# A change to a kernel

A Trainium2 kernel in raw Bass. Each change is traced through the code before it is run; then its result is given, and at the end why.

## The inputs

From the reference program:

~~~python
kernel_name = 'mk_gnn_preln_d1_gnn_r32_5bd920'
_drawn_inputs = setup_inputs
def setup_inputs(seed: int=0):
    np.random.seed(seed)
    _w = jnp.asarray
    def _rec_inputs():
        import jax
        import jax.numpy as jnp
        _gk = jax.random.key(seed)
        x = -0.0005121 + 1.001 * jax.random.normal(jax.random.fold_in(_gk, 1), (3125, 64), jnp.float32)
        _s = jax.random.randint(jax.random.fold_in(_gk, 2), (25000,), 0, 3125, jnp.int32)
        _d = jax.random.randint(jax.random.fold_in(_gk, 3), (25000,), 0, 3125, jnp.int32)
        _loop = jnp.arange(3125, dtype=jnp.int32)
        src = jnp.concatenate([_s, _d, _loop])
        dst = jnp.concatenate([_d, _s, _loop])
        _o = jnp.argsort(dst, stable=True)
        src = src[_o]
        dst = dst[_o]
        edge_attr_3 = 0.000669165 + 0.999965 * jax.random.normal(jax.random.fold_in(_gk, 11), (53125, 3), jnp.float32)
        return (x, src, dst, edge_attr_3)
    x, src, dst, edge_attr_3 = _rec_inputs()
    def _L0_gnn_setup():
        import jax, jax.numpy as jnp
        import numpy as np
        N_NODES = 50000
        N_EDGES = 25000
        IN_NF = 64
        HID_NF = 64
        OUT_NF = 64
        def _linear_init(key, fan_in, fan_out):
            kw, kb = jax.random.split(key)
            bound = 1.0 / np.sqrt(fan_in)
            W = jax.random.uniform(kw, (fan_in, fan_out), jnp.float32, -bound, bound)
            b = jax.random.uniform(kb, (fan_out,), jnp.float32, -bound, bound)
            return (W, b)
        key = jax.random.key(seed)
        ks = jax.random.split(key, 9)
        h = jax.random.normal(ks[0], (N_NODES, IN_NF), jnp.float32)
        edges_index = jax.random.randint(ks[1], (2, N_EDGES), 0, N_NODES, jnp.int64)
        coord_diff = jax.random.normal(ks[2], (N_EDGES, 3), jnp.float32)
        We1, be1 = _linear_init(ks[3], 2 * IN_NF + 1, HID_NF)
        We2, be2 = _linear_init(ks[4], HID_NF, HID_NF)
        Wa, ba = _linear_init(ks[5], HID_NF, 1)
        Wn1, bn1 = _linear_init(ks[6], HID_NF + IN_NF, HID_NF)
        Wn2, bn2 = _linear_init(ks[7], HID_NF, OUT_NF)
        return {'h': h, 'edges_index': edges_index, 'coord_diff': coord_diff, 'We1': We1, 'be1': be1, 'We2': We2, 'be2': be2, 'Wa': Wa, 'ba': ba, 'Wn1': Wn1, 'bn1': bn1, 'Wn2': Wn2, 'bn2': bn2}
    _L0_gnn_all = _L0_gnn_setup()
    _L0_gnn_in = {k: v for k, v in _L0_gnn_all.items() if k in ('We1', 'be1', 'We2', 'be2', 'Wa', 'ba', 'Wn1', 'bn1', 'Wn2', 'bn2')}
    del _L0_gnn_all
    return {'x': x, 'src': src, 'dst': dst, 'edge_attr_3': edge_attr_3, 'L0_gnn_We1': _L0_gnn_in['We1'], 'L0_gnn_be1': _L0_gnn_in['be1'], 'L0_gnn_We2': _L0_gnn_in['We2'], 'L0_gnn_be2': _L0_gnn_in['be2'], 'L0_gnn_Wa': _L0_gnn_in['Wa'], 'L0_gnn_ba': _L0_gnn_in['ba'], 'L0_gnn_Wn1': _L0_gnn_in['Wn1'], 'L0_gnn_bn1': _L0_gnn_in['bn1'], 'L0_gnn_Wn2': _L0_gnn_in['Wn2'], 'L0_gnn_bn2': _L0_gnn_in['bn2']}
def setup_inputs(seed=0):
    import zlib
    import numpy as np
    out = dict(_drawn_inputs(seed))
    spreads = {}
    factors = {'edge_attr_3': 200.0,
     'L0_gnn_be1': 200.0,
     'L0_gnn_Wa': 8.0,
     'L0_gnn_bn1': 3.535,
     'L0_gnn_be2': 47.144,
     'L0_gnn_We1': 8.0}
    for name, (base, spread) in spreads.items():
        noise = np.random.default_rng([zlib.crc32(name.encode()), seed]).standard_normal(out[name].shape)
        drawn = base * np.exp(spread * noise) if base else spread * noise
        out[name] = jnp.asarray(drawn.astype(out[name].dtype))
    for name, factor in factors.items():
        out[name] = (out[name] * factor).astype(out[name].dtype)
    return out
~~~

## The kernel

This version passes the check below. Parts that the changes do not touch are left out, as marked.

~~~python
import concourse.bass as bass
from concourse import mybir
from contextlib import ExitStack
import math
def graph_layer(nc, x, src, dst, edge_attr, We1, be1, We2, be2, Wa, ba, Wn1, bn1, Wn2, bn2, out):
    f32 = mybir.dt.float32
    i32 = mybir.dt.int32
    u32 = mybir.dt.uint32
    i16 = mybir.dt.int16
    bf16 = mybir.dt.bfloat16
    ALU = mybir.AluOpType
    ACT = mybir.ActivationFunctionType
    AX = mybir.AxisListType
    NODES, F = x.shape
    EDGES = src.shape[0]
    P = 128
    TILES = 4
    CH = TILES * P
    CHUNKS = -(-EDGES // CH)
    FULL = EDGES // CH
    REST = EDGES - FULL * CH
    SLOTS = 8
# ... lines 23 to 25 left out
    NP = 125
    NB = NODES // NP
    SPARE = 3136
    ROWS = SPARE + P
    ACCS = 2
    PER_ACC = TILES // ACCS
    EPS = 1e-5
    GROUP = 4
    GROUPS = [range(g, min(g + GROUP, NB)) for g in range(0, NB, GROUP)]
    PARTS = 3
    PF = PARTS * F
# ... lines 37 to 45 stand in the diff
    shares = [[(i, max(lo, i * NB) - i * NB, min(hi, (i + 1) * NB) - i * NB) for i in range(len(DENSE))
               if max(lo, i * NB) < min(hi, (i + 1) * NB)] for lo, hi in zip(cuts, cuts[1:])]
    SHARE = max(hi - lo for lo, hi in zip(cuts, cuts[1:]))
# ... lines 49 to 56 left out
    with ctx:
        def sb(name, shape, dt=f32):
            return ctx.enter_context(nc.sbuf_tensor(name, shape, dt))
        def pb(name, shape):
            return ctx.enter_context(nc.psum_tensor(name, shape, f32))
        def sem(name):
            return ctx.enter_context(nc.semaphore(name))
# ... lines 64 to 72 left out
        ident = sb("ident", [P, P])
# ... lines 74 to 77 left out
        limit = sb("limit", [P, 1])
        channel = sb("channel", [P, 1])
# ... lines 80 to 89 stand in the diff
        w_radial9 = sb("w_radial9", [PARTS * PARTS, F], bf16)
# ... lines 91 to 103 stand in the diff
        arena = sb("arena", [P, 5888])
        free = [0]
        def part(columns, dt=f32):
            at = free[0]
            free[0] += columns
            v = arena[0:CHUNKS, at:at + columns]
# ... lines 110 to 120 left out
        half = SHARE * CH // 2
# ... lines 122 to 148 left out
        logit = [sb(f"logit{d}", [P, TILES]) for d in range(2)]
        att = [sb(f"att{d}", [P, TILES]) for d in range(2)]
# ... lines 151 to 174 stand in the diff
        dve_seq = sem("dve_seq")
        rows_made = sem("rows_made")
        rows_out = sem("rows_out")
        radial_out = sem("radial_out")
        cols_in_psum = sem("cols_in_psum")
        cols_taken = sem("cols_taken")
# ... lines 181 to 188 stand in the diff
        h_made = sem("h_made")
        hT_in_psum = sem("hT_in_psum")
        hT_taken = sem("hT_taken")
# ... lines 192 to 194 left out
        mid_made = sem("mid_made")
        parts_made = sem("parts_made")
# ... lines 197 to 237 left out
        scattered = [sem(f"scattered{k}") for k in range(ACCS)]
        aggs_in = [sem(f"aggs_in{k}") for k in range(2)]
# ... lines 240 to 242 left out
        aggT_taken = sem("aggT_taken")
# ... lines 244 to 246 left out
        y_made = sem("y_made")
        result_made = sem("result_made")
# ... lines 249 to 255 stand in the diff
            with engine.Fori(1, ROUNDS - 1) as n:
                for s in range(SLOTS):
                    step(n, s, SLOTS, SLOTS)
            for s in range(SLOTS):
# ... lines 260 to 265 stand in the diff
            for table, parts, done in ((a_table, a_parts, a_out), (b_table, b_parts, b_out)):
                engine.dma_start(table[0:NODES, :].rearrange("(p b) f -> p b f", b=NB)[:, own, :],
                                 parts[0:NP, own, :, :].rearrange("p b k f -> p b (k f)")).then_inc(done, 16)
        def ahead(n, s, steps):
# ... lines 270 to 276 left out
        def _(sp):
            sp.wait_ge(padded, 2)
            for flat, tile, done in ((dst, dst_i, edges_in), (src, src_i, edges_in)):
# ... lines 280 to 282 left out
                sp.dma_start(tile[FULL:CHUNKS, 0:REST],
                             flat[FULL * CH:EDGES].rearrange("(c e) -> c e", c=1)).then_inc(done, 16)
            sp.wait_ge(attr_padded, 1)
            v = edge_attr[0:FULL * CH, :].rearrange("(c e) k -> c e k", e=CH)
            sp.dma_start(attr[0:SPLIT, :, :], v[0:SPLIT, :, :]).then_inc(attr_in, 16)
# ... lines 288 to 293 stand in the diff
                             zeros_bf[0:F // 2, 0:(ROWS - NODES) * PF // (F // 2)]).then_inc(table_pads, 16)
            sp.wait_ge(rows_made, 2)
            sp.dma_start(dst_rows[:, :], dst_h[:, :]).then_inc(rows_out, 16)
            sp.dma_start(src_rows[:, :], src_h[:, :]).then_inc(rows_out, 16)
            def store_radial():
                sp.wait_ge(rows_made, 3)
                sp.wait_ge(parts_made, 2 * len(GROUPS))
                v = radial_rows.rearrange("c (i j) e -> c i j e", j=PARTS)
                for j in range(PARTS):
                    sp.dma_start(v[:, :, j, :], radial3[:, :, :]).then_inc(radial_out, 16)
            def broadcast(rows, c, n):
                return rows[bass.ds(c, 1), :].to_broadcast([n, CH])
# ... lines 306 to 308 left out
            def load_window(c, s):
                first = sp.value_load(dst[bass.ds(c * CH, 1)].rearrange("(a b) -> a b", a=1),
                                      min_val=0, max_val=NODES - 1)
                sp.dma_start(window[s].rearrange("p k f -> p (k f)"),
                             b_table[bass.ds(first, WIN), :]).then_inc(win_in[s], 16)
# ... lines 314 to 326 left out
            for i in range(PARTS):
                sp.dma_start(w_radial9[PARTS * i:PARTS * (i + 1), :], w_radial_rows[:, :]).then_inc(w_rows_in, 16)
            store_tables(sp, 0, EARLY)
            store_radial()
            sp.wait_ge(radial_out, 16 * PARTS)
# ... lines 332 to 335 left out
            with sp.Fori(0, ROUNDS - 1) as n:
                for s in range(SLOTS):
                    c = n * SLOTS + s
                    for i, slot in enumerate(DENSE):
# ... lines 340 to 342 left out
                    sp.wait_ge(z1_made, c + 1)
# ... lines 344 to 359 stand in the diff
        def _(pool):
            nc.gpsimd.memset(ones[:, :], 1.0).then_inc(ones_made, 1)
            pool.wait_ge(ones_made, 1)
            nc.gpsimd.affine_select(out=ident[:, :], in_=ones[:, :], compare_op=ALU.is_equal, fill=0.0,
# ... lines 364 to 369 left out
            nc.gpsimd.tensor_copy(ident_bf[:, :], ident[:, :]).then_inc(consts, 1)
# ... lines 371 to 374 left out
            nc.gpsimd.tensor_tensor(attr2, attr, attr, ALU.mult).then_inc(squares_made, 1)
            pool.wait_ge(squares_made, 1)
            nc.gpsimd.tensor_tensor(radial, attr2[:, :, 0], attr2[:, :, 1], ALU.add).then_inc(squares_made, 1)
            pool.wait_ge(squares_made, 2)
            nc.gpsimd.tensor_tensor(radial, radial, attr2[:, :, 2], ALU.add).then_inc(radial_made, 1)
# ... lines 380 to 404 left out
            def step(n, s, before, after):
# ... lines 406 to 410 left out
                for j in range(TILES):
# ... lines 412 to 416 left out
                    if before or j >= ACCS:
                        pool.wait_ge(scattered[j % ACCS], after_scatters(c) + 16 * (j // ACCS))
                    met()
                    nc.gpsimd.indirect_dma_start(
# ... lines 421 to 423 left out
                        compute_op=ALU.add).then_inc(scattered[j % ACCS], 16)
# ... lines 425 to 428 left out
            pool.wait_ge(zeroed, 16 * ACCS)
            chunk_rounds(pool, step)
        @block.scalar
# ... lines 432 to 451 stand in the diff
            nc.scalar.activation(weight[:, :], weight[:, :], ACT.Exp).then_inc(weight_made, 1)
            act.wait_ge(std_made, 1)
            nc.scalar.activation(table_loaded[:, :], stat[:, 2, 0:1], ACT.Sigmoid)
            act.wait_ge(zeros_made, 1)
            for k in range(ACCS):
# ... lines 457 to 466 stand in the diff
                for t, parts in enumerate((a_parts, b_parts)):
                    last = nc.scalar.copy(parts[0:NP, blocks[0]:blocks[-1] + 1, 1, :],
                                          ab_left[g % 2][:, 0:len(blocks), t, :])
                last.then_inc(mid_made, 1)
            take_hT(0)
            for g, blocks in enumerate(GROUPS):
                if g + 1 < len(GROUPS):
                    take_hT(g + 1)
                act.wait_ge(ab_in_psum, g + 1)
                v = ab_psum(g)
                for t, parts in enumerate((a_parts, b_parts)):
                    last = nc.scalar.copy(parts[0:NP, blocks[0]:blocks[-1] + 1, 0, :], v[:, :, t, :])
                last.then_inc(hi_made, 1)
                if g:
                    mid(g - 1)
                if g == 2:
                    act.wait_ge(radial_made, 1)
                    nc.scalar.copy(radial3[:, 0, :], radial).then_inc(radial_hi, 1)
                if g == 4:
                    act.wait_ge(radial_left, 1)
                    nc.scalar.copy(radial3[:, 1, :], attr2[:, :, 0]).then_inc(radial_mid, 1)
            mid(len(GROUPS) - 1)
            store_tables(act, EARLY, len(GROUPS))
            act.wait_ge(weights_in, LOADED_W)
            def dense_copy(n, i):
                act.wait_ge(dense_used, parts_until(n, DENSE[i]) + 1)
                for j in range(0, TILES, 2):
                    last = nc.scalar.copy(gath[DENSE[i]][:, j * PF:(j + 2) * PF], zt[j // 2][:, 0:2 * PF])
                last.then_inc(dense_copied, 1)
# ... lines 496 to 498 left out
            def sigmoid1(c, s):
                act.wait_ge(z1_made, c + 1)
                nc.scalar.activation(sig1[s % 2][:, :], z1[s % 2][0:F, :], ACT.Sigmoid,
                                     bias=be1_col[:, :]).then_inc(sig1_made, 1)
            sigmoid1(0, 0)
            def copy_sums(n, s, reused):
# ... lines 505 to 509 left out
                nc.scalar.copy(summed[s].rearrange("p t f -> p (t f)"), zs[s % 2][:, 0:TILES * (F + 1)]).then_inc(sum_copied, 1)
            def step(n, s, before, after):
# ... lines 512 to 516 left out
                nc.scalar.activation(sig2[d][:, :, :].rearrange("p t f -> p (t f)"), z2[d][:, 0:TILES * F],
                                     ACT.Sigmoid).then_inc(sig2_made, 1)
# ... lines 519 to 523 left out
                nc.scalar.activation(att[d][:, :], logit[d][:, :], ACT.Sigmoid,
                                     bias=ba_col[:, :]).then_inc(att_made, 1)
                act.wait_ge(att_made, c + 1)
                for j in range(TILES):
                    last = nc.scalar.mul(message[d][:, j, 0:F], e2[d][:, j, :], att[d][:, j:j + 1])
                last.then_inc(message_made, 1)
# ... lines 530 to 545 stand in the diff
            seq = [0]
            def link(ins):
                seq[0] += 1
                ins.then_inc(dve_seq, 1)
                dve.wait_ge(dve_seq, seq[0])
            nc.vector.memset(src_i[SPLIT:CHUNKS, :], NODES).then_inc(padded, 1)
# ... lines 552 to 557 stand in the diff
            nc.vector.tensor_scalar(weight[:, :], channel[:, :], -math.log(EDGE_BASE), (P // 2 - 1) * math.log(EDGE_BASE),
                                    ALU.mult, ALU.add).then_inc(weight_made, 1)
# ... lines 560 to 574 stand in the diff
            link(nc.vector.reciprocal(stat[:, 3, :], stat[:, 2, :]))
            link(nc.vector.tensor_tensor(stat[:, 4, :], stat[:, 3, :], stat[:, 3, :], ALU.mult))
            link(nc.vector.tensor_tensor(stat[:, 4, :], stat[:, 4, :], stat[:, 1, :], ALU.mult))
            link(nc.vector.tensor_scalar(stat[:, 4, :], stat[:, 4, :], -0.5, 1.5, ALU.mult, ALU.add))
            link(nc.vector.tensor_tensor(stat[:, 5, :], stat[:, 4, :], stat[:, 3, :], ALU.mult))
            for g, blocks in enumerate(GROUPS):
                own = slice(blocks[0], blocks[-1] + 1)
                nc.vector.scalar_tensor_tensor(
                    h[:, own, :], xc[:, own, :], 0.0,
                    stat[:, 5, own].rearrange("p (b a) -> p b a", a=1).to_broadcast([NP, len(blocks), F]),
                    ALU.max, ALU.mult).then_inc(h_made, 1)
# ... lines 586 to 602 left out
            def radial_stage(g):
                if g == 3:
                    dve.wait_ge(radial_hi, 1)
                    nc.vector.tensor_tensor(attr2[:, :, 0], radial, radial3[:, 0, :],
                                            ALU.subtract).then_inc(radial_left, 1)
                if g == 5:
                    dve.wait_ge(radial_mid, 1)
                    nc.vector.tensor_tensor(radial3[:, 2, :], attr2[:, :, 0], radial3[:, 1, :],
                                            ALU.subtract).then_inc(rows_made, 1)
# ... lines 612 to 615 left out
            def edge_columns():
                dve.wait_ge(spread_in_psum, 1)
                link(nc.vector.tensor_reduce(worst[:, :], z1[0][:, CHUNKS:2 * CHUNKS], axis=AX.X, op=ALU.max))
                link(nc.vector.tensor_scalar(fits[:, :], worst[:, :], (WIN - 1) / 2.0, None, ALU.is_le))
                nc.vector.tensor_copy(fits_i[0:1, 0:1], fits[0:1, 0:1]).then_inc(windows_known, 1)
                link(nc.vector.tensor_scalar(win_row[:, :], z1[0][:, 0:CHUNKS], channel[:, 0:1], 1.0, ALU.add, ALU.add))
                nc.vector.tensor_scalar(win_row[:, :], win_row[:, :], fits[:, 0:1], 1.0, ALU.mult,
                                        ALU.subtract).then_inc(windows_known, 1)
                for t, cols in enumerate((src_cols, dst_cols)):
                    dve.wait_ge(cols_in_psum, t + 1)
                    link(nc.vector.tensor_copy(cols[:, :, :].rearrange("p c t -> p t c"),
                                               z2[t][:, 0:TILES * CHUNKS].rearrange("p (t c) -> p t c", t=TILES)))
                for c in range(2):
                    gather_indices(c, c)
            def low(g):
                blocks = GROUPS[g]
                dve.wait_ge(mid_made, g + 1)
                for t, parts in enumerate((a_parts, b_parts)):
                    own = parts[0:NP, blocks[0]:blocks[-1] + 1, :, :]
                    nc.vector.tensor_tensor(own[:, :, 2, :], ab_left[g % 2][:, 0:len(blocks), t, :], own[:, :, 1, :],
                                            ALU.subtract).then_inc(parts_made, 1)
            for g, blocks in enumerate(GROUPS):
                dve.wait_ge(hi_made, g + 1)
                if g >= 2:
                    dve.wait_ge(parts_made, 2 * (g - 1))
                for t, parts in enumerate((a_parts, b_parts)):
                    last = nc.vector.tensor_tensor(ab_left[g % 2][:, 0:len(blocks), t, :], ab_psum(g)[:, :, t, :],
                                                   parts[0:NP, blocks[0]:blocks[-1] + 1, 0, :], ALU.subtract)
                last.then_inc(left_made, 1)
                if g:
                    low(g - 1)
                radial_stage(g)
            low(len(GROUPS) - 1)
            edge_columns()
            dve.wait_ge(weights_in, LOADED_W)
            dve.wait_ge(windows_known, 2)
            def dense_one_hots(n, w):
                at = 0
                for i, lo, hi in shares[w]:
                    if lo == 0:
                        dve.wait_ge(dense_in[i], 16 * (n + 1))
                    for b in range(lo, hi):
                        last = nc.vector.tensor_scalar(dense_onehot[w % 2][:, at, :], dense_src[i][:, :],
                                                       node_of[0:NP, b:b + 1], None, ALU.is_equal)
                        at += 1
                last.then_inc(dense_made, 1)
# ... lines 662 to 701 left out
            def step(n, s, before, after):
# ... lines 703 to 705 left out
                for j in range(TILES):
                    last = nc.vector.tensor_scalar(same[d][:, j, :], src_bc[s][:, j * P:(j + 1) * P],
# ... lines 708 to 712 left out
                nc.vector.tensor_tensor(e2[d][:, :, :].rearrange("p t f -> p (t f)"), z2[d][:, 0:TILES * F],
                                        sig2[d][:, :, :].rearrange("p t f -> p (t f)"), ALU.mult).then_inc(e2_made, 1)
                dve.wait_ge(e2_made, c + 1)
                nc.vector.tensor_tensor(ewa[d][:, :, :], e2[d][:, :, :],
                                        wa[:, :].rearrange("p (t f) -> p t f", t=1).to_broadcast([P, TILES, F]),
                                        ALU.mult).then_inc(ewa_made, 1)
# ... lines 719 to 721 left out
                nc.vector.tensor_reduce(logit[d][:, :], ewa[d][:, :, :], axis=AX.X, op=ALU.add).then_inc(logit_made, 1)
# ... lines 723 to 729 left out
            chunk_rounds(dve, step)
            scatter_rows(ROUNDS - 1, SLOTS - 1)
# ... lines 732 to 759 stand in the diff
                pe.wait_ge(diag_made, 1)
                nc.tensor.matmul(z1[0][:, 0:2 * CHUNKS], ones[0:CHUNKS, :],
                                 diag[:, :, :].rearrange("p a c -> p (a c)"), start=True, stop=True).then_inc(spread_in_psum, 1)
                pe.wait_ge(floats_made, 2)
                for t, rows in enumerate((src_f, dst_f)):
                    for j in range(TILES):
                        last = nc.tensor.matmul(z2[t][:, j * CHUNKS:(j + 1) * CHUNKS], rows[:, j * P:(j + 1) * P],
                                                ident[0:CHUNKS, 0:CHUNKS], start=True, stop=True)
                    last.then_inc(cols_in_psum, 1)
            pe.wait_ge(consts, 4)
            def h_transposed(g):
# ... lines 771 to 782 stand in the diff
                pe.wait_ge(hT_taken, g + 1)
                if g >= 2:
# ... lines 785 to 791 stand in the diff
            pe.wait_ge(windows_known, 2)
            pe.wait_ge(parts_made, 2 * len(GROUPS))
            pe.wait_ge(w_rows_in, 16 * PARTS)
            all_fit = pe.value_load(fits_i[0:1, 0:1], min_val=0, max_val=1)
            def dense_products(n, w, part, opening=False):
                if part == len(shares[w]):
                    return
                i, lo, hi = shares[w][part]
                at = sum(end - start for _, start, end in shares[w][:part])
# ... lines 801 to 808 left out
                for b in range(lo, hi):
                    for j in range(TILES):
                        last = nc.tensor.matmul(zt[j // 2][:, j % 2 * PF:(j % 2 + 1) * PF],
# ... lines 812 to 814 left out
                last.then_inc(dense_used, 1)
# ... lines 816 to 819 left out
            def first_layer(n, s):
# ... lines 821 to 838 left out
                for j in range(TILES):
                    for k in range(PARTS):
                        last = picked(s, gath[s], j, k)
                last.then_inc(z1_made, 1)
# ... lines 843 to 848 stand in the diff
                c = n * SLOTS + s
# ... lines 850 to 852 left out
                for j in range(TILES):
                    last = nc.tensor.matmul(zs[d][:, j * (F + 1):(j + 1) * (F + 1)], same[d][:, j, :],
                                            message[d][:, j, :], start=True, stop=True)
                last.then_inc(sum_made, 1)
            def step(n, s, before, after):
# ... lines 858 to 860 left out
                for j in range(TILES):
                    last = nc.tensor.matmul(z2[d][:, j * F:(j + 1) * F], e1[d][:, j * P:(j + 1) * P], we2[:, :],
                                            start=True, stop=True)
                last.then_inc(z2_made, 1)
# ... lines 865 to 872 left out
            chunk_rounds(pe, step)
# ... lines 874 to 905 stand in the diff
    import numpy as _np
# ... lines 907 to 919 left out
~~~

## The check

Each version is built for the chip and then run in the instruction-level simulator with its race detector on. The run must end, and the outputs must be finite and agree with the reference within bounds. A version can fail by a data race, a semaphore race, a deadlock, NaN or inf, wrong values, a read of memory that it has not written, or a refusal by the build. The simulator fills memory that was never written with NaN and refuses most reads of bytes that still belong to an earlier tile.

## Change 1, to the kernel above

~~~diff
--- before.py
+++ after.py
@@ -37,9 +37,11 @@
     DENSE = [2, 5, 7]
     DENSE_LEAD = 2
     EDGE_BASE = 3.0
+    PAIRS = -(-NB // 2)
+    NODE_PAIRS = [range(q, min(q + 4, PAIRS)) for q in range(0, PAIRS, 4)]
     EARLY = 4
-    X_HALVES = [slice(0, NB // 2), slice(NB // 2, NB)]
     SPLIT = 96
+    FINAL_HALVES = [slice(0, 16), slice(16, NB)]
     assert NP * NB == NODES and ROUNDS * SLOTS == CHUNKS and CHUNKS <= P and FULL == CHUNKS - 1
     assert NODES + WIN <= ROWS and NODES < SPARE and (ROWS * F) % P == 0
     cuts = [len(DENSE) * NB * w // SLOTS for w in range(SLOTS + 1)]
@@ -80,10 +82,10 @@
         node_of = sb("node_of", [P, NB])
         zeros = sb("zeros", [P, ROWS * F // P])
         zeros_bf = zeros.bitcast(bf16)
-        we1ab = sb("we1ab", [F, 2 * F])
+        we1ab = sb("we1ab", [2 * F, 2 * F])
         we2 = sb("we2", [F + 1, F])
-        wn1 = sb("wn1", [2 * F, F])
-        wn2 = sb("wn2", [F, F])
+        wn1 = sb("wn1", [2 * F, 2, 2 * F])
+        wn2 = sb("wn2", [2 * F, 2 * F])
         bn2_all = sb("bn2_all", [NP, F])
         w_radial = sb("w_radial", [1, 2, F])
         w_radial3 = sb("w_radial3", [1, PARTS, F], bf16)
@@ -91,13 +93,12 @@
         wa = sb("wa", [P, F])
         ba_col = sb("ba_col", [P, 1])
         be1_col = sb("be1_col", [F, 1])
-        bn1_col = sb("bn1_col", [F, 1])
+        bn1_col = sb("bn1_col", [2 * F, 1])
         xs = sb("xs", [NP, NB, F])
         xc = sb("xc", [NP, NB, F])
-        h = sb("h", [NP, NB, F])
+        h = sb("h", [NP, 2 * PAIRS, F])
         stat = sb("stat", [NP, 6, NB])
-        nodesT = sb("nodesT", [2 * F, NB * NP])
-        hT = nodesT[0:F, :]
+        hT = sb("hT", [2 * F, PAIRS * NP])
         a_parts = sb("a_parts", [P, NB, PARTS, F], bf16)
         b_parts = sb("b_parts", [P, NB, PARTS, F], bf16)
         ab_left = [sb(f"ab_left{g}", [NP, GROUP, 2, F]) for g in range(2)]
@@ -151,24 +152,28 @@
         same = [sb(f"same{d}", [P, TILES, P]) for d in range(2)]
         message = [sb(f"message{d}", [P, TILES, F + 1]) for d in range(2)]
         shift = [sb(f"shift{d}", [P, TILES]) for d in range(2)]
-        aggs = [v[0:NP, :, :, :].rearrange("p b k f -> p (b k f)").bitcast(f32)[:, 0:NB * F]
+        aggs = [v[0:NP, :, :, :].rearrange("p b k f -> p (b k f)").bitcast(f32)[:, 0:2 * PAIRS * F]
                 .rearrange("p (b f) -> p b f", f=F) for v in (a_parts, b_parts)]
-        sig3 = arena[0:F, 0:NB * NP]
-        final = sb("final", [P, NB * NP])
-        n1 = final[0:F, :]
+        aggT = sb("aggT", [2 * F, PAIRS * NP])
+        sig3 = arena[:, 0:PAIRS * NP]
+        final = sb("final", [P, SLOTS * TILES * PF // 2])
+        n1 = final[:, 0:PAIRS * NP]
         gath_b = [final[:, s * TILES * PF // 2:(s + 1) * TILES * PF // 2].bitcast(bf16) for s in range(SLOTS)]
         result = xc
         z1 = [pb(f"z1_{d}", [P, 512]) for d in range(2)]
         z2 = [pb(f"z2_{d}", [P, 512]) for d in range(2)]
         zs = [pb(f"zs_{d}", [P, 512]) for d in range(2)]
         zt = [pb(f"zt_{d}", [P, 512]) for d in range(2)]
-        NODE_BANKS = [*z1, *z2, *zs, *zt]
+        NODE_BANKS = [*z1, *z2]
+        Y_BANKS = [*zs, *zt]
         padded = sem("padded")
         attr_padded = sem("attr_padded")
         ones_made = sem("ones_made")
         zeros_made = sem("zeros_made")
         edges_in = sem("edges_in")
         attr_in = sem("attr_in")
+        weights_zeroed = sem("weights_zeroed")
+        we1_in = sem("we1_in")
         weights_in = sem("weights_in")
         x_in = sem("x_in")
         consts = sem("consts")
@@ -181,8 +186,6 @@
         diag_made = sem("diag_made")
         spread_in_psum = sem("spread_in_psum")
         windows_known = sem("windows_known")
-        xc_made = sem("xc_made")
-        squares_in_h = sem("squares_in_h")
         floats_made = sem("floats_made")
         var_made = sem("var_made")
         std_made = sem("std_made")
@@ -249,7 +252,7 @@
         result_out = sem("result_out")
         def after_scatters(c):
             return 16 * PER_ACC * c
-        LOADED_W = 16 * 11
+        LOADED_W = 16 * 14
         def chunk_rounds(engine, step):
             for s in range(SLOTS):
                 step(0, s, s, SLOTS)
@@ -260,6 +263,8 @@
                 step(ROUNDS - 1, s, SLOTS, SLOTS - 1 - s)
         def ab_psum(g):
             return zt[g % 2][0:NP, 0:len(GROUPS[g]) * 2 * F].rearrange("p (b t f) -> p b t f", t=2, f=F)
+        def pairs(g):
+            return range(GROUPS[g][0] // 2, GROUPS[g][-1] // 2 + 1)
         def store_tables(engine, first, end):
             engine.wait_ge(parts_made, 2 * end)
             own = slice(GROUPS[first][0], GROUPS[end - 1][-1] + 1)
@@ -288,6 +293,19 @@
             sp.dma_start(attr[SPLIT:FULL, :, :], v[SPLIT:FULL, :, :]).then_inc(attr_in, 16)
             sp.dma_start(attr[FULL:CHUNKS, 0:REST, :],
                          edge_attr[FULL * CH:EDGES, :].rearrange("(c e) k -> c e k", c=1)).then_inc(attr_in, 16)
+            sp.wait_ge(weights_zeroed, 2)
+            sp.dma_start(we2[0:F, :], We2[:, :]).then_inc(weights_in, 16)
+            sp.dma_start(we2[F:F + 1, :], be2.rearrange("(a f) -> a f", a=1)).then_inc(weights_in, 16)
+            for k in range(2):
+                own = slice(k * F, (k + 1) * F)
+                for half in range(2):
+                    sp.dma_start(wn1[own, half, own], Wn1[half * F:(half + 1) * F, :]).then_inc(weights_in, 16)
+                sp.dma_start(wn2[own, own], Wn2[:, :]).then_inc(weights_in, 16)
+                sp.dma_start(bn1_col[own, :], bn1.rearrange("(f a) -> f a", a=1)).then_inc(weights_in, 16)
+            sp.dma_start(bn2_all[:, :], bn2.rearrange("(a f) -> a f", a=1).to_broadcast([NP, F])).then_inc(weights_in, 16)
+            sp.dma_start(wa[:, :], Wa.rearrange("f a -> a f").to_broadcast([P, F])).then_inc(weights_in, 16)
+            sp.dma_start(ba_col[:, :], ba.rearrange("(a f) -> a f", a=1).to_broadcast([P, 1])).then_inc(weights_in, 16)
+            sp.dma_start(be1_col[:, :], be1.rearrange("(f a) -> f a", a=1)).then_inc(weights_in, 16)
             sp.wait_ge(zeros_made, 1)
             for table in (a_table, b_table):
                 sp.dma_start(table[NODES:ROWS, :].rearrange("r f -> (r f)").rearrange("(p q) -> p q", p=F // 2),
@@ -344,16 +362,13 @@
                     sp.wait_ge(same_made, c + 1)
                     load_rows(c + SLOTS, s)
                     load_window(c + SLOTS, s)
-            halves = [(0, EARLY), (EARLY, len(GROUPS))]
-            for half, (first, end) in enumerate(halves):
-                own = slice(GROUPS[first][0], GROUPS[end - 1][-1] + 1)
+            for half, own in enumerate(FINAL_HALVES):
                 for k in range(ACCS):
                     sp.wait_ge(scattered[k], after_scatters(CHUNKS))
                     sp.dma_start(aggs[k][:, own, :], acc[k][0:NODES, :].rearrange("(p b) f -> p b f", b=NB)[:, own, :]
                                  ).then_inc(aggs_in[half], 16)
-            for first, end in halves:
-                own = slice(GROUPS[first][0], GROUPS[end - 1][-1] + 1)
-                sp.wait_ge(result_made, end)
+            for half, own in enumerate(FINAL_HALVES):
+                sp.wait_ge(result_made, [2, len(NODE_PAIRS)][half])
                 sp.dma_start(out.rearrange("(p b) f -> p b f", b=NB)[:, own, :], result[:, own, :]).then_inc(result_out, 16)
             sp.wait_ge(result_out, 32)
         @block.gpsimd
@@ -432,20 +447,9 @@
         def _(act):
             act.dma_start(xs[:, :, :], x.rearrange("(p b) f -> p b f", b=NB)).then_inc(x_in, 16)
             act.dma_start(w_radial[:, 0, :], We1[2 * F:2 * F + 1, :]).then_inc(w_row_in, 16)
-            act.dma_start(we1ab[:, 0:F], We1[0:F, :]).then_inc(weights_in, 16)
-            act.dma_start(we1ab[:, F:2 * F], We1[F:2 * F, :]).then_inc(weights_in, 16)
-            act.dma_start(we2[0:F, :], We2[:, :]).then_inc(weights_in, 16)
-            act.dma_start(we2[F:F + 1, :], be2.rearrange("(a f) -> a f", a=1)).then_inc(weights_in, 16)
-            act.dma_start(wn1[:, :], Wn1[:, :]).then_inc(weights_in, 16)
-            act.dma_start(wn2[:, :], Wn2[:, :]).then_inc(weights_in, 16)
-            act.dma_start(bn2_all[:, :], bn2.rearrange("(a f) -> a f", a=1).to_broadcast([NP, F])).then_inc(weights_in, 16)
-            act.dma_start(wa[:, :], Wa.rearrange("f a -> a f").to_broadcast([P, F])).then_inc(weights_in, 16)
-            act.dma_start(ba_col[:, :], ba.rearrange("(a f) -> a f", a=1).to_broadcast([P, 1])).then_inc(weights_in, 16)
-            act.dma_start(be1_col[:, :], be1.rearrange("(f a) -> f a", a=1)).then_inc(weights_in, 16)
-            act.dma_start(bn1_col[:, :], bn1.rearrange("(f a) -> f a", a=1)).then_inc(weights_in, 16)
-            for k, own in enumerate(X_HALVES):
-                act.wait_ge(xc_made, k + 1)
-                nc.scalar.activation(h[:, own, :], xc[:, own, :], ACT.Square).then_inc(squares_in_h, 1)
+            for k in range(2):
+                act.dma_start(we1ab[k * F:(k + 1) * F, 0:F], We1[0:F, :]).then_inc(we1_in, 16)
+                act.dma_start(we1ab[k * F:(k + 1) * F, F:2 * F], We1[F:2 * F, :]).then_inc(we1_in, 16)
             act.wait_ge(var_made, 1)
             nc.scalar.activation(stat[:, 2, :], stat[:, 1, :], ACT.Sqrt).then_inc(std_made, 1)
             act.wait_ge(weight_made, 1)
@@ -457,10 +461,9 @@
                 act.dma_start(acc[k].rearrange("r f -> (r f)").rearrange("(p q) -> p q", p=P),
                               zeros[:, :]).then_inc(zeroed, 16)
             def take_hT(g):
-                blocks = GROUPS[g]
-                w = len(blocks) * NP
+                o, w = pairs(g)[0] * NP, len(pairs(g)) * NP
                 act.wait_ge(hT_in_psum, g + 1)
-                nc.scalar.copy(hT[:, blocks[0] * NP:blocks[0] * NP + w], zs[g % 2][0:F, 0:w]).then_inc(hT_taken, 1)
+                nc.scalar.copy(hT[:, o:o + w], zs[g % 2][:, 0:w]).then_inc(hT_taken, 1)
             def mid(g):
                 blocks = GROUPS[g]
                 act.wait_ge(left_made, g + 1)
@@ -530,16 +533,16 @@
             chunk_rounds(act, step)
             copy_sums(ROUNDS - 1, SLOTS - 1, True)
             def take_aggT(g):
-                o, w = GROUPS[g][0] * NP, len(GROUPS[g]) * NP
+                o, w = NODE_PAIRS[g][0] * NP, len(NODE_PAIRS[g]) * NP
                 act.wait_ge(aggT_in_psum, g + 1)
-                nc.scalar.copy(nodesT[F:2 * F, o:o + w], NODE_BANKS[g][F:2 * F, 0:w]).then_inc(aggT_taken, 1)
+                nc.scalar.copy(aggT[:, o:o + w], Y_BANKS[g][:, 0:w]).then_inc(aggT_taken, 1)
             take_aggT(0)
-            for g, blocks in enumerate(GROUPS):
-                o, w = blocks[0] * NP, len(blocks) * NP
-                if g + 1 < len(GROUPS):
+            for g, own in enumerate(NODE_PAIRS):
+                o, w = own[0] * NP, len(own) * NP
+                if g + 1 < len(NODE_PAIRS):
                     take_aggT(g + 1)
                 act.wait_ge(z3_made, g + 1)
-                nc.scalar.activation(sig3[:, o:o + w], NODE_BANKS[g][0:F, 0:w], ACT.Sigmoid,
+                nc.scalar.activation(sig3[:, o:o + w], NODE_BANKS[g][:, 0:w], ACT.Sigmoid,
                                      bias=bn1_col[:, :]).then_inc(sig3_made, 1)
         @block.vector
         def _(dve):
@@ -552,6 +555,9 @@
             nc.vector.memset(dst_i[SPLIT:CHUNKS, :], NODES).then_inc(padded, 1)
             nc.vector.memset(attr[SPLIT:CHUNKS, :, :], 0.0).then_inc(attr_padded, 1)
             nc.vector.memset(zeros[:, :], 0.0).then_inc(zeros_made, 1)
+            nc.vector.memset(wn1[:, :, :], 0.0).then_inc(weights_zeroed, 1)
+            nc.vector.memset(wn2[:, :], 0.0).then_inc(weights_zeroed, 1)
+            nc.vector.memset(h[:, NB:2 * PAIRS, :], 0.0)
             for d in range(2):
                 nc.vector.memset(e1[d][F:F + 1, :], 1.0)
             dve.wait_ge(consts, 4)
@@ -560,15 +566,11 @@
             dve.wait_ge(x_in, 16)
             link(nc.vector.tensor_reduce(stat[:, 0, :], xs[:, :, :], axis=AX.X, op=ALU.add))
             link(nc.vector.tensor_scalar(stat[:, 0, :], stat[:, 0, :], 1.0 / F, None, ALU.mult))
-            for own in X_HALVES:
-                n_own = own.stop - own.start
-                nc.vector.tensor_tensor(xc[:, own, :], xs[:, own, :],
-                                        stat[:, 0, own].rearrange("p (b a) -> p b a", a=1).to_broadcast([NP, n_own, F]),
-                                        ALU.subtract).then_inc(xc_made, 1)
-            for k, own in enumerate(X_HALVES):
-                dve.wait_ge(squares_in_h, k + 1)
-                last = nc.vector.tensor_reduce(stat[:, 3, own], h[:, own, :], axis=AX.X, op=ALU.add)
-            link(last)
+            link(nc.vector.tensor_tensor(xc[:, :, :], xs[:, :, :],
+                                         stat[:, 0, :].rearrange("p (b a) -> p b a", a=1).to_broadcast([NP, NB, F]),
+                                         ALU.subtract))
+            link(nc.vector.tensor_tensor(h[:, 0:NB, :], xc[:, :, :], xc[:, :, :], ALU.mult))
+            link(nc.vector.tensor_reduce(stat[:, 3, :], h[:, 0:NB, :], axis=AX.X, op=ALU.add))
             nc.vector.tensor_scalar(stat[:, 1, :], stat[:, 3, :], 1.0 / F, EPS, ALU.mult, ALU.add).then_inc(var_made, 1)
             dve.wait_ge(var_made, 1)
             dve.wait_ge(std_made, 1)
@@ -732,28 +734,30 @@
             nc.vector.tensor_tensor(xs[:, :, :], xs[:, :, :],
                                     bn2_all[:, :].rearrange("p (b f) -> p b f", b=1).to_broadcast([NP, NB, F]),
                                     ALU.add).then_inc(x_made, 1)
+            nc.vector.memset(aggs[0][:, NB:2 * PAIRS, :], 0.0)
             dve.wait_ge(x_made, 1)
-            for g, blocks in enumerate(GROUPS):
-                own = slice(blocks[0], blocks[-1] + 1)
-                dve.wait_ge(aggs_in[g // EARLY], 16 * ACCS)
+            for g, own in enumerate(NODE_PAIRS):
+                own = slice(2 * own[0], min(2 * own[-1] + 2, NB))
+                dve.wait_ge(aggs_in[g // 2], 16 * ACCS)
                 nc.vector.tensor_tensor(aggs[0][:, own, :], aggs[0][:, own, :], aggs[1][:, own, :],
                                         ALU.add).then_inc(agg_made, 1)
             def silu3(g):
-                o, w = GROUPS[g][0] * NP, len(GROUPS[g]) * NP
+                o, w = NODE_PAIRS[g][0] * NP, len(NODE_PAIRS[g]) * NP
                 dve.wait_ge(sig3_made, g + 1)
-                nc.vector.scalar_tensor_tensor(n1[:, o:o + w], NODE_BANKS[g][0:F, 0:w], bn1_col[:, 0:1],
+                nc.vector.scalar_tensor_tensor(n1[:, o:o + w], NODE_BANKS[g][:, 0:w], bn1_col[:, 0:1],
                                                sig3[:, o:o + w], ALU.add, ALU.mult).then_inc(n1_made, 1)
             def add_x(g):
-                own = slice(GROUPS[g][0], GROUPS[g][-1] + 1)
+                own = slice(2 * NODE_PAIRS[g][0], min(2 * NODE_PAIRS[g][-1] + 2, NB))
+                n_own = own.stop - own.start
                 dve.wait_ge(y_made, g + 1)
                 nc.vector.tensor_tensor(result[:, own, :],
-                                        NODE_BANKS[g][0:NP, 0:len(GROUPS[g]) * F].rearrange("p (b f) -> p b f", f=F),
+                                        Y_BANKS[g][0:NP, 0:n_own * F].rearrange("p (b f) -> p b f", f=F),
                                         xs[:, own, :], ALU.add).then_inc(result_made, 1)
-            for g in range(len(GROUPS)):
+            for g in range(len(NODE_PAIRS)):
                 silu3(g)
                 if g:
                     add_x(g - 1)
-            add_x(len(GROUPS) - 1)
+            add_x(len(NODE_PAIRS) - 1)
         @block.tensor
         def _(pe):
             def edge_columns():
@@ -771,12 +775,13 @@
                 pe.wait_ge(h_made, g + 1)
                 if g >= 2:
                     pe.wait_ge(hT_taken, g - 1)
-                for i, b in enumerate(GROUPS[g]):
-                    last = nc.tensor.matmul(zs[g % 2][0:F, i * NP:(i + 1) * NP], h[:, b, :], ident[0:NP, 0:NP],
-                                            start=True, stop=True)
+                for i, q in enumerate(pairs(g)):
+                    last = nc.tensor.matmul(zs[g % 2][:, i * NP:(i + 1) * NP],
+                                            h[:, 2 * q:2 * q + 2, :].rearrange("p b f -> p (b f)"),
+                                            ident[0:NP, 0:NP], start=True, stop=True)
                 last.then_inc(hT_in_psum, 1)
             h_transposed(0)
-            pe.wait_ge(weights_in, LOADED_W)
+            pe.wait_ge(we1_in, 64)
             for g, blocks in enumerate(GROUPS):
                 if g + 1 < len(GROUPS):
                     h_transposed(g + 1)
@@ -785,7 +790,8 @@
                     pe.wait_ge(left_made, g - 1)
                 for i, b in enumerate(blocks):
                     last = nc.tensor.matmul(zt[g % 2][0:NP, i * 2 * F:(i + 1) * 2 * F],
-                                            hT[:, b * NP:(b + 1) * NP], we1ab[:, :], start=True, stop=True)
+                                            hT[b % 2 * F:(b % 2 + 1) * F, b // 2 * NP:(b // 2 + 1) * NP],
+                                            we1ab[b % 2 * F:(b % 2 + 1) * F, :], start=True, stop=True)
                 last.then_inc(ab_in_psum, 1)
                 if g == 3:
                     edge_columns()
@@ -843,6 +849,7 @@
             for w in range(DENSE_LEAD):
                 for part in range(2):
                     dense_products(0, w, part, opening=True)
+            pe.wait_ge(weights_in, LOADED_W)
             first_layer(0, 0)
             first_layer(0, 1)
             def sum_by_src(n, s):
@@ -874,32 +881,33 @@
             sum_by_src(ROUNDS - 1, SLOTS - 1)
             def agg_transposed(g):
                 pe.wait_ge(agg_made, g + 1)
-                for i, b in enumerate(GROUPS[g]):
-                    last = nc.tensor.matmul(NODE_BANKS[g][F:2 * F, i * NP:(i + 1) * NP], aggs[0][:, b, :],
+                for i, q in enumerate(NODE_PAIRS[g]):
+                    last = nc.tensor.matmul(Y_BANKS[g][:, i * NP:(i + 1) * NP],
+                                            aggs[0][:, 2 * q:2 * q + 2, :].rearrange("p b f -> p (b f)"),
                                             ident[0:NP, 0:NP], start=True, stop=True)
                 last.then_inc(aggT_in_psum, 1)
             def second_product(g):
                 pe.wait_ge(n1_made, g + 1)
-                for i, b in enumerate(GROUPS[g]):
-                    last = nc.tensor.matmul(NODE_BANKS[g][0:NP, i * F:(i + 1) * F], n1[:, b * NP:(b + 1) * NP],
+                for i, q in enumerate(NODE_PAIRS[g]):
+                    last = nc.tensor.matmul(Y_BANKS[g][0:NP, i * 2 * F:(i + 1) * 2 * F], n1[:, q * NP:(q + 1) * NP],
                                             wn2[:, :], start=True, stop=True)
                 last.then_inc(y_made, 1)
             pe.wait_ge(sum_copied, CHUNKS)
             pe.wait_ge(scattered[ACCS - 1], after_scatters(CHUNKS - 1))
-            for g, blocks in enumerate(GROUPS):
-                o, w = blocks[0] * NP, len(blocks) * NP
-                nc.tensor.matmul(NODE_BANKS[g][0:F, 0:w], wn1[0:F, :], nodesT[0:F, o:o + w], start=True, stop=False)
+            for g, own in enumerate(NODE_PAIRS):
+                o, w = own[0] * NP, len(own) * NP
+                nc.tensor.matmul(NODE_BANKS[g][:, 0:w], wn1[:, 0, :], hT[:, o:o + w], start=True, stop=False)
             agg_transposed(0)
-            for g, blocks in enumerate(GROUPS):
-                o, w = blocks[0] * NP, len(blocks) * NP
-                if g + 1 < len(GROUPS):
+            for g, own in enumerate(NODE_PAIRS):
+                o, w = own[0] * NP, len(own) * NP
+                if g + 1 < len(NODE_PAIRS):
                     agg_transposed(g + 1)
                 pe.wait_ge(aggT_taken, g + 1)
-                nc.tensor.matmul(NODE_BANKS[g][0:F, 0:w], wn1[F:2 * F, :], nodesT[F:2 * F, o:o + w], start=False,
+                nc.tensor.matmul(NODE_BANKS[g][:, 0:w], wn1[:, 1, :], aggT[:, o:o + w], start=False,
                                  stop=True).then_inc(z3_made, 1)
                 if g:
                     second_product(g - 1)
-            second_product(len(GROUPS) - 1)
+            second_product(len(NODE_PAIRS) - 1)
 _INS = ['x', 'src', 'dst', 'edge_attr_3', 'L0_gnn_We1', 'L0_gnn_be1', 'L0_gnn_We2', 'L0_gnn_be2', 'L0_gnn_Wa',
         'L0_gnn_ba', 'L0_gnn_Wn1', 'L0_gnn_bn1', 'L0_gnn_Wn2', 'L0_gnn_bn2']
 def kernel(**inputs):
~~~

### Trace

1. The hunks in order.
 - Constants: `PAIRS`=13, `NODE_PAIRS`=[0-3],[4-7],[8-11],[12], `FINAL_HALVES`=0:16 and 16:25. `X_HALVES` goes.
 - Weights: `we1ab` [128,128], `wn1` [128,2,128], `wn2` [128,128], `bn1_col` [128,1].
 - `h` gets 26 blocks; `hT` [128,1625] replaces `nodesT`.
 - `aggs` views 26 blocks; `aggT` is new. `sig3` and `n1` are 128x1625; `final` is 3072 columns. `NODE_BANKS`=z1,z2 and `Y_BANKS`=zs,zt.
 - Semaphores: `weights_zeroed` and `we1_in` added, `xc_made` and `squares_in_h` removed, `LOADED_W`=224.
 - `pairs(g)` is added.
 - SP: 14 weight loads, final halves.
 - ACT: We1 loads, no squares, `take_hT`, `take_aggT`, sigmoid.
 - DVE: memsets, one-piece centring, aggregate, `silu3`, `add_x`.
 - PE: pair transposes, row-offset A/B products, moved weight wait, node update.

2. Weight counts. SP issues we2 and be2 (2), then per k two `wn1`, one `wn2`, one `bn1_col` (8 in all), then bn2, wa, ba, be1 (4). The sum is 14, and 16*14=224 is `LOADED_W`. ACT issues four We1 loads, and `pe.wait_ge(we1_in, 64)` takes the full 64. Each wait asks for the full total, so DMA engines finishing in any order cannot satisfy it early. The Trainium skill's DMA page says that only the full 16 of a DMA means all its data landed.

3. Could the loads into `wn1` and `wn2` cross their memsets? SP runs `sp.wait_ge(weights_zeroed, 2)`, and each memset adds one. DVE reaches them after memsets with no wait in front, so SP cannot hang there. `wn1[own, half, own]` puts Wn1's half on diagonal block k; the zero blocks remain. All 128 rows are written.

4. Does PE use a late weight early? Before the moved wait, PE runs `h_transposed` (h, ident), the A/B products (`we1ab`), `edge_columns` and the dense products. None of the printed lines in that span reads we2, wn1 or wn2. `pe.wait_ge(weights_in, LOADED_W)` precedes `first_layer(0, 0)`. ACT and DVE keep their waits before be1, ba, wa, bn1 and bn2.

5. Statistics. The chain is sum, scale, subtract into `xc`, square into `h[:, 0:NB, :]`, reduce to `stat[:, 3, :]`, each inside `link`, so each result is awaited. The removed ACT squares take both their semaphores and both waits with them in the printed code. The h write for group g comes after the linked reduce that read h. No stale read or WAR remains.

6. Block 25 of h. It is written by `nc.vector.memset(h[:, NB:2 * PAIRS, :], 0.0)` without an increment. PE reads it in pair 12 after `h_made`>=7, posted by a later DVE instruction. The skill's PSUM page calls VectorE's queue strict FIFO, with updates firing on completion, and many linked waits lie between. The zeros are in place, so no NaN enters.

7. Transposes and hT. g=0: pairs 0,1, w=250, columns 0:250. g=3: pairs 6,7, columns 750:1000. g=6: pair 12, columns 1500:1625. The stationary is [125,128], the moving operand [125,125], the output [128,125] in zs[g%2]. Reuse waits `hT_taken`>=g-1: at g=2 the count 1 says group 0 was copied. `take_hT` writes all 128 rows.

8. A/B products. b=0 uses hT[0:64, 0:125] with we1ab[0:64]; b=1 uses hT[64:128, 0:125] with we1ab[64:128]; b=24 uses rows 0:64, columns 1500:1625. Operands share start partitions 0 or 64, so they are legal, and odd nodes sit in the upper half as the pair transpose made them. Columns i*128 fill at most 512 floats.

9. Suspicion: b=0 and b=1 are on different row tiles, and both write `zt[g % 2][0:NP, ...]`, one bank and the same quadrants, with no wait between. The Trainium skill's PSUM page says different row tiles may not access one bank at the same time and that software must keep them apart; two such writes can raise the collision error. That is a genuine chip hazard, and no printed line separates the pair. Against it as the check's verdict: the same instruction queue issues both, their columns are disjoint, and the TensorE page has matmuls starting and finishing in program order. Whether the detector models overlap inside the array is not shown. For values each product is complete with `start=True, stop=True`, so cleared bits of neighbours do not matter. This stays open as the one candidate for a bank conflict.

10. Buffers in the late phase. aggs takes 26*64=1664 floats of the 2400 in a_parts. The memset of block 25 covers bytes 6400:6656, inside blocks 16 and 17 of a_parts. Can PE still be reading them for dense products? The memset follows DVE's last chunk. Its e2 consumes that chunk's z2, which rests on its z1, and PE issued and finished the dense products before that; the wait on z2 itself lies in left-out lines. The aggregate DMAs write blocks 0:25 only, beside the memset's bytes.

11. `final` shrinks from 3125 to 3072 columns. The last gather slot ends at 8*384=3072, and n1 needs 1625. sig3 now spans partitions 0:128 of the arena, but it is written after z3, when PE has finished every earlier reader of chunk data.

12. Aggregate. g=0: 0:8, g=1: 8:16, g=2: 16:24, g=3: 24:25. `aggs_in[g // 2]` matches 0:16 and 16:25, each awaited at 32. Pair 12 reads block 25, zeroed earlier in DVE's queue than the fourth `agg_made`.

13. PSUM in the node update. PE waits `sum_copied`>=CHUNKS, after ACT's last zs read; earlier z1, z2 and zt readers lie upstream of the messages. The z3 groups open in z1 and z2; transposes go to zs and zt, so no other `start=True` clears an open group. For g=0: wn1 half 0 with hT[:,0:500], aggT copied, half 1 with `start=False`. K is 128, so these use no partial row tile. Y_BANKS[g] is rewritten only after `n1_made`, which follows z3 and so `aggT_taken`.

14. Output. Pair i writes Y columns i*128:(i+1)*128, two blocks of 64, in node order. `add_x` reads n_own*64: 512, 512, 512, 64. Pair 12's spare block is finite and ignored. Result waits are 2 for blocks 0:16 and 4 for the rest, which match. Both block-diagonal products give the former sums.

15. Space: hT plus aggT add 500 bytes, wn1 768, wn2 256, h 256, and final drops 212. The growth is about 1.5 KiB, and the total cannot be formed here.

16. Weighing: counts, layouts, zero padding and WAR waits close. The riskiest new access is the pair of row tiles into one zt bank. The PE queue and the disjoint columns order the bytes, while the chip rule on row tiles leaves a chance of a bank-conflict report. A pass is the more likely forecast, with B as the alternative.

Verdict before the run: it passes the check (chance of passing: 64 in 100).

### Result

The version failed with a data race.

~~~text
PsumBankConflict: PSUM bank conflict (core 0): PE WRITE(zt_0) and the earlier PE WRITE(zt_0) both use PSUM bank 6, partitions 0-31, and nothing orders them: the earlier instruction is PE instruction #5 and engine PE is only synchronized with PE instructions through #2. PSUM collision: two Tensor Engine matmuls from different row tiles (stationary operands at SBUF partitions 0 and 64, tiling mode 64x128) write the same PSUM bank quadrant (partitions 0-124 and 0-124) without ordering. The PE array runs different row tiles of one tiling mode concurrently; on trn2 this is NRT error 1004 (PSUM_COLLISION) at 4 or more fp32 columns per matmul and silently wrong sums at 1-2 columns.
Prior Instruction I-3737 :  PE Matmult wait:S[hT_taken]>=1 out=[dt.float32@zt_0_set:[[512, 125], [1, 128]]] in=[dt.float32@we1ab_set:[[128, 64], [1, 128]], dt.float32@hT_set:[[1625, 64], [1, 125]]] start_tensor_calc=True stop_tensor_calc=True tile_size=(64, 128) tile_position=(0, 0) 
Current Instruction I-3738 :  PE Matmult out=[dt.float32@zt_0_set+128:[[512, 125], [1, 128]]] in=[dt.float32@we1ab_set+8192:[[128, 64], [1, 128]], dt.float32@hT_set+104000:[[1625, 64], [1, 125]]] start_tensor_calc=True stop_tensor_calc=True tile_size=(64, 128) tile_position=(64, 0) 
~~~

## Trying a fix

Step 9 found this fault. Instructions I-3737 and I-3738 are its b=0 and b=1 products, tile_position (0, 0) and (64, 0), both in bank 6 of zt_0; PE is synchronized only through #2. A repair must order the odd blocks' products after completion of the even ones.

~~~diff
--- before.py
+++ after.py
@@ -192,4 +192,5 @@
         h_made = sem("h_made")
         hT_in_psum = sem("hT_in_psum")
+        even_in_psum = sem("even_in_psum")
         hT_taken = sem("hT_taken")
         ab_in_psum = sem("ab_in_psum")
@@ -789,8 +790,13 @@
                 if g >= 2:
                     pe.wait_ge(left_made, g - 1)
-                for i, b in enumerate(blocks):
-                    last = nc.tensor.matmul(zt[g % 2][0:NP, i * 2 * F:(i + 1) * 2 * F],
-                                            hT[b % 2 * F:(b % 2 + 1) * F, b // 2 * NP:(b // 2 + 1) * NP],
-                                            we1ab[b % 2 * F:(b % 2 + 1) * F, :], start=True, stop=True)
+                for k in range(min(2, len(blocks))):
+                    if k:
+                        last.then_inc(even_in_psum, 1)
+                        pe.wait_ge(even_in_psum, g + 1)
+                    for b in blocks[k::2]:
+                        i = b - blocks[0]
+                        last = nc.tensor.matmul(zt[g % 2][0:NP, i * 2 * F:(i + 1) * 2 * F],
+                                                hT[k * F:(k + 1) * F, b // 2 * NP:(b // 2 + 1) * NP],
+                                                we1ab[k * F:(k + 1) * F, :], start=True, stop=True)
                 last.then_inc(ab_in_psum, 1)
                 if g == 3:
~~~

Each full group finishes its two even products, posts even_in_psum, and only then issues the odd ones. The count is g + 1 for groups 0 to 5; group 6 has block 24 alone and needs no wait. Reuse of a zt bank still waits on left_made, which follows the odd products. Output columns are unchanged. One more semaphore is used, and a later fault hidden by this early stop, such as a race in the node update, remains possible. Chance of passing: 84 in 100.

The patched version passed the check.

The run confirms that ordering each group's odd products after its even ones removes the conflict and that no further fault shows in the check; the patched version was not run on a chip. The wait on `even_in_psum` cures the fault. It is not the only repair, though the text before the patch says that one must order the odd products after the even ones: the opposite order with a wait, or a separate PSUM bank for each row tile, would also keep the two row tiles apart. It gives up the overlap of even and odd products inside a group, while the pair transposes and the A/B products on both halves of `hT` stay.

## Why change 1 failed

The rule is in the Trainium skill's PSUM page: different row tiles may not access one bank at the same time, and software must separate them. Before the change both operands started at partition 0 for every block, so there was one row tile. A chip would be harmed too: the page measured error 1004 at 4 or more fp32 columns, and each product here writes 128.

The trace in hindsight. Step 9 found the exact pair and the rule, then discounted both: "the same instruction queue issues both, their columns are disjoint, and the TensorE page has matmuls starting and finishing in program order." Starting and finishing in order does not exclude overlap. The same TensorE page shows matmuls of different row tiles running concurrently, with starts about 4 ns apart. The slices `b % 2 * F` at K=64 and the single bank `zt[g % 2]` with no wait between settled it before the run.

Step 9 also left open whether the detector models overlap, and step 16 let that doubt favour a pass. Step 16's claim that "The PE queue and the disjoint columns order the bytes" repeats the same mistake. The recounted totals in steps 2, 7, 10, 12 and 15 hold.

To carry over. When a change makes matmuls with K at or below 64 start at different SBUF partitions, check that products from different row tiles of one tiling mode go to different PSUM banks or quadrants, or that a wait or an explicit drain puts the later product after the completion of the earlier one. Program order on the TensorE queue and disjoint columns are not enough.
